# A change to a kernel

A Trainium2 kernel in raw Bass. Each change is traced through the code before it is run; then its result is given, and at the end why.

## The inputs

From the reference program:

~~~python
kernel_name = 'mk_adaln_d2_jaxref_r8_0e26ff'
~~~

The reference program's inputs, by name, type and shape:

~~~text
L0_attn_x: float32 [4, 1024, 128]
L0_attn_W_in: float32 [128, 512]
L0_attn_b_in: float32 [512]
L0_attn_conv_w: float32 [256, 1, 4]
L0_attn_conv_b: float32 [256]
L0_attn_A: float32 [256, 16]
L0_attn_C: float32 [256, 16]
L0_attn_Dp: float32 [256]
L0_attn_W_out: float32 [256, 128]
L0_attn_b_out: float32 [128]
L0_ffn_w_ln1: float32 [128]
L0_ffn_Wq: float32 [128, 1024]
L0_ffn_Wkva: float32 [128, 48]
L0_ffn_Wkvb: float32 [16, 512]
L0_ffn_Wo: float32 [1024, 128]
L0_ffn_w_ln2: float32 [128]
L0_ffn_Wgate: float32 [128, 8]
L0_ffn_expert_bias: float32 [8]
L0_ffn_Wg: float32 [8, 128, 64]
L0_ffn_Wu: float32 [8, 128, 64]
L0_ffn_Wd: float32 [8, 64, 128]
L0_ffn_sWg: float32 [1, 128, 64]
L0_ffn_sWu: float32 [1, 128, 64]
L0_ffn_sWd: float32 [1, 64, 128]
L0_c: float32 [4, 128]
L0_wmod: float32 [128, 768]
L1_attn_Wd_q_w: float32 [128, 64]
L1_attn_Wd_q_b: float32 [64]
L1_attn_Wu_q_w: float32 [64, 128]
L1_attn_Wu_q_b: float32 [128]
L1_attn_Wq_r_w: float32 [64, 128]
L1_attn_Wq_r_b: float32 [128]
L1_attn_Wk_r_w: float32 [128, 128]
L1_attn_Wk_r_b: float32 [128]
L1_attn_Wd_kv_w: float32 [128, 64]
L1_attn_Wd_kv_b: float32 [64]
L1_attn_Wu_k_w: float32 [64, 128]
L1_attn_Wu_k_b: float32 [128]
L1_attn_Wu_v_w: float32 [64, 128]
L1_attn_Wu_v_b: float32 [128]
L1_attn_Wo_w: float32 [128, 128]
L1_attn_Wo_b: float32 [128]
L1_ffn_Wr: float32 [128, 8]
L1_ffn_W1: float32 [8, 128, 512]
L1_ffn_b1: float32 [8, 512]
L1_ffn_W2: float32 [8, 512, 128]
L1_ffn_b2: float32 [8, 128]
L1_ffn_fw1: float32 [128, 512]
L1_ffn_fb1: float32 [512]
L1_ffn_fw2: float32 [512, 128]
L1_ffn_fb2: float32 [128]
L1_c: float32 [4, 128]
L1_wmod: float32 [128, 768]
~~~

## The kernel

This version passes the check below. Parts that the changes do not touch are left out, as marked.

~~~python
import numpy as np
from contextlib import ExitStack, contextmanager
import concourse.bass as bass
from concourse import mybir
F32 = mybir.dt.float32
BF16 = mybir.dt.bfloat16
ALU = mybir.AluOpType
ACT = mybir.ActivationFunctionType
AX = mybir.AxisListType
B, T, D = 4, 1024, 128
N = B * T
E = 256
NS = 16
H = 16
HG = 4
NG = H // HG
CH = 512
# ... lines 18 to 43 left out
def begin(nc, S, A):
    with stage(nc) as ctx:
        def sb(name, shape):
            return ctx.enter_context(nc.sbuf_tensor("b_" + name, shape, F32))
        def sem(name):
            return semaphore(nc, ctx, "b_" + name)
# ... lines 50 to 153 left out
def mean_rows(pe, S, ps, sq, b):
    for k in range(4):
        for c in range(2):
            h, q = 4 * (b // 2) + k, 2 * (b % 2) + c
            at = b * T + c * CH + k * 128
            last = pe.matmul(ps[32 * q:32 * q + 32, 0:128], S.mean_sel[:, h, :], sq[:, at:at + 128], start=(h == 0), stop=(h == 2 * B - 1))
    return last
def spread_rows(pe, S, ps, rows, pair):
    for k in range(4):
        for q in range(4):
            h, at = 4 * pair + k, pair * 2 * T + q * CH + k * 128
# ... lines 165 to 215 left out
def rmsnorm(nc, S, src, dst, weight, name):
    with stage(nc) as ctx:
# ... lines 218 to 220 left out
        squared, meansq, root, inverted, spread = [semaphore(nc, ctx, f"{name}_{x}") for x in
# ... lines 222 to 245 left out
def recurrent(nc, S, A):
    PAD = 3
    with ExitStack() as outer:
        xconv = outer.enter_context(nc.sbuf_tensor("xconv", [128, 2, N], F32))
        sz = outer.enter_context(nc.sbuf_tensor("sz", [128, 2, N], F32))
# ... lines 251 to 255 left out
        with stage(nc) as ctx:
            ROUNDS, TOLERANCE, STEPS = 6, 1e-5, 64
            xp = ctx.enter_context(nc.sbuf_tensor("xp", [128, 2, B, PAD + T], F32))
# ... lines 259 to 313 left out
            def _(act):
                act.wait_ge(padded, 1)
                for x in range(4 * B):
                    b, kind, m = x // 4, x // 2 % 2, x % 2
                    act.wait_ge(projected, x + 1)
                    to = sz[:, m, batch(b)] if kind else xp[:, m, b, PAD:PAD + T]
# ... lines 320 to 456 left out
def latent_weights(nc, ctx, S, A):
    def sb(name, shape):
        return ctx.enter_context(nc.sbuf_tensor("l_" + name, shape, F32))
    W = S.latent = State()
    W.Wq, W.Wk, W.Wl, W.Wvo = sb("Wq", [D, H, 64]), sb("Wk", [D, 128]), sb("Wl", [D, 16]), sb("Wvo", [128, NG, D])
    W.cos, W.sin, W.one_row, W.mask = sb("cos", [128, T]), sb("sin", [128, T]), sb("one_row", [128, 1]), sb("mask", [128, CH])
    W.sums = sb("sums", [128, 128])
    W.WqnT, W.WkvbD, W.Wo = sb("WqnT", [128, NG, D]), sb("WkvbD", [128, NG, D]), sb("Wo", [128, NG, D])
    W.loaded = semaphore(nc, ctx, "l_weights_loaded")
    W.count = 11
def load_latent_weights(sp, S, A):
    W = S.latent
    for to, x in ((W.WqnT, "Wq_nT"), (W.Wo, "Wo0")):
        sp.dma_start(to[:, :, :], A[x].rearrange("(g p) d -> p g d", p=128)).then_inc(W.loaded, 16)
    sp.dma_start(W.WkvbD[:, :, :], A["WkvbD"].rearrange("p (g d) -> p g d", g=NG)).then_inc(W.loaded, 16)
    for to, x in ((W.Wk, "WkA"), (W.Wl, "Wkv_l"), (W.cos, "cosP"), (W.sin, "sinP"), (W.one_row, "one_row"), (W.mask, "mask_wide"),
                  (W.sums, "sums_of0")):
# ... lines 474 to 480 left out
def latent_scores(nc, S, A, xn):
    R, M, KT, NGR = 16, 17, T // 128, B * NG
    NQ, NOB, NB, PR, NFIRST = 3, 6, 3, 4, 6
# ... lines 484 to 538 left out
    for n, first, last, lo, hi in edges:
        span = [n * NI + k for k in range(first, last + 1)]
        weight = [STEPS[k % NI][3] + 256 for k in span]
        total, at, share = sum(cost(u) for u in units[lo:hi]), lo, 0
# ... lines 543 to 558 left out
    with stage(nc) as ctx:
        def sb(name, shape, dt=F32):
            return ctx.enter_context(nc.sbuf_tensor("l_" + name, shape, dt))
        def sem(name):
            return semaphore(nc, ctx, "l_" + name)
        W = S.latent
        Wq, Wk, Wl, Wvo, cos, sin, one_row, mask = W.Wq, W.Wk, W.Wl, W.Wvo, W.cos, W.sin, W.one_row, W.mask
        Q = [sb(f"Q{i}", [128, 2, 2, CH]) for i in range(NQ)]
        Qh = [sb(f"Qh{i}", [128, 2, T], BF16) for i in range(2)]
        Ql = [sb(f"Ql{i}", [128, 2, T], BF16) for i in range(2)]
        K = [sb(f"K{i}", [128, T]) for i in range(2)]
# ... lines 570 to 576 left out
        inv = [sb(f"inv{i}", [128, T]) for i in range(2)]
# ... lines 578 to 581 left out
        ps_st = [ctx.enter_context(nc.psum_tensor(f"l_ps_st{i}", [128, 2, CH], F32)) for i in range(2)]
# ... lines 583 to 589 left out
        st_ready, consumed, selected, pv_done = sem("st_ready"), sem("consumed"), sem("selected"), sem("pv_done")
        m_ready, m_landed = sem("m_ready"), [sem("m_landed0"), sem("m_landed1")]
        m_turned = sem("m_turned")
        o_kept, sums_stored, flat_loaded, inverted = sem("o_kept"), sem("sums_stored"), sem("flat_loaded"), sem("inverted")
        inv_stored, inv_loaded, normed = sem("inv_stored"), sem("inv_loaded"), sem("normed")
        spread_last, normed_last, out_made = sem("spread_last"), sem("normed_last"), sem("out_made")
# ... lines 596 to 635 left out
        def _(pe):
# ... lines 637 to 719 left out
            def out_last(c, g0, g1):
                for g in range(g0, g1):
                    if g == 0:
                        pe.wait_ge(normed, 2 * (NGR - 1))
                    if g == NG - 1:
                        pe.wait_ge(normed_last, 2 * (c + 1))
                    last = pe.matmul(ps_t[:, 1 + c, :], Wvo[:, g, :], o[((B - 1) * NG + g) % NOB][:, c * CH:(c + 1) * CH],
                                     start=(g == 0), stop=(g == NG - 1))
                if g1 == NG:
                    last.then_inc(out_made, 1)
# ... lines 730 to 743 left out
            for n in range(NGR):
                for i in range(NI):
                    if i in turn_steps(n):
                        turn(turn_steps(n)[i])
                    lo, hi = emitted(n, i - 1), emitted(n, i)
# ... lines 749 to 767 left out
        def _(act):
# ... lines 769 to 793 left out
            for n in range(NGR):
                for i, (c, kt, q0, w) in enumerate(STEPS):
                    if i in turn_steps(n):
                        turned(turn_steps(n)[i])
                    for p in range(2):
                        e = 2 * (n * NI + i) + p
                        act.wait_ge(st_ready, e + 1)
                        if e >= PR:
                            act.wait_ge(pv_done, e // 2 - 1)
                        act.activation(P[e % PR][:, :, 0:w], ps_st[slot["s", n, i, p] % 2][:, :, 0:w], ACT.Exp, scale=0.125).then_inc(consumed, 1)
# ... lines 804 to 811 left out
        def _(pool):
            for b in range(B):
                pool.memset(V[b][:, :, 0:1], 1.0).then_inc(ones_set, 1)
            def rotate(u):
# ... lines 816 to 819 left out
                pool.tensor_tensor(t2[r % 2][:, :], t2[r % 2][:, :], sin[:, cols], ALU.mult).then_inc(rotated, 1)
                if units[u][0] == "q" and x >= NQ:
                    pool.wait_ge(st_ready, 2 * NI * (x - NQ + 1))
                if units[u][0] == "k" and x >= 2:
                    pool.wait_ge(st_ready, 2 * NI * NG * (x - 1))
# ... lines 825 to 832 left out
            def norm(n, c):
                cols = slice(c * CH, (c + 1) * CH)
                pool.wait_ge(inv_loaded, 16 * HG * (n + 1))
                pool.wait_ge(o_kept, 2 * n + 2)
                pool.tensor_tensor(o[n % NOB][:, cols], o[n % NOB][:, cols], inv[n % 2][:, cols], ALU.mult).then_inc(normed, 1)
            for u in range(SCORES_FROM):
                rotate(u)
            for n in range(NGR):
                for i, (c, kt, q0, w) in enumerate(STEPS):
                    if i in DIAGONAL:
                        for p in range(2):
                            e = 2 * (n * NI + i) + p
                            pool.wait_ge(consumed, slot["s", n, i, p] + 1)
# ... lines 846 to 856 left out
        def _(dve):
# ... lines 858 to 861 left out
            def take(u):
# ... lines 863 to 865 left out
                if kind == "max":
                    _, n, qt, p, lo, w = unit
                    for a in range(2):
                        ps = ps_t[:, (t + a) % NB, 0:w]
                        to = m_half[:, lo // CH, a, p, qt:qt + 1]
                        dve.wait_ge(tile_ready, t + a + 1)
                        if lo + w == (qt + 1) * 128:
                            dve.tensor_tensor_reduce(out=masked[(t + a) % NB][:, 0:w], in0=ps, in1=mask[:, CH - w:CH], scale=-1.0, scalar=-NEG,
                                                     op0=ALU.add, op1=ALU.min, accum_out=to).then_inc(tile_freed, 1)
                        else:
                            dve.tensor_reduce(to, ps, AX.X, ALU.max, negate=True).then_inc(tile_freed, 1)
# ... lines 877 to 900 left out
            def invert(n):
                dve.wait_ge(flat_loaded, 16 * (n + 1))
                dve.reciprocal(flat[n % 2][:, :], flat[n % 2][:, :]).then_inc(inverted, 1)
# ... lines 904 to 908 left out
            def divide_last(c):
                n, cols = NGR - 1, slice(c * CH, (c + 1) * CH)
                dve.wait_ge(spread_last, c + 1)
                if c == 0:
                    dve.wait_ge(normed, 2 * (NGR - 2))
                dve.reciprocal(inv[n % 2][:, cols], ps_t[:, 0, :]).then_inc(normed_last, 1)
                dve.wait_ge(normed_last, 2 * c + 1)
                dve.tensor_tensor(o[n % NOB][:, cols], o[n % NOB][:, cols], inv[n % 2][:, cols], ALU.mult).then_inc(normed_last, 1)
            def add_last(c):
                cols = batch(B - 1, c)
                dve.wait_ge(out_made, c + 1)
# ... lines 920 to 933 left out
            divide_last(1)
            add_last(1)
def head_weights(nc, ctx, S, A):
    def sb(name, shape):
# ... lines 938 to 944 stand in the diff
def load_head_weights(sp, S, A):
    W = S.head
    for to, x in ((W.Wd[:, 0, :], "Wd_q"), (W.Wd[:, 1, :], "Wd_kv"), (W.bd[0:64, :], "bd_q"), (W.bd[64:128, :], "bd_kv"),
# ... lines 948 to 954 stand in the diff
    D6 = 8 * len(QP)
# ... lines 956 to 962 stand in the diff
        for k, (x, c) in enumerate(PROJECT):
            AT[(b - 1) * NG + k // 4, (1, 3, 9, 11)[k % 4]] = (x, b, c)
    for b in range(B - 1):
        AT[(b + 1) * NG + 2, 2] = ("out", b, 0)
# ... lines 967 to 977 left out
    item = {x: k for k, x in enumerate(order)}
    sums1 = nc.dram_tensor("sums1", [NGR, HG, T], F32).ap()
    inv1 = nc.dram_tensor("inverse_sums1", [NGR, HG, T], F32).ap()
    with stage(nc) as ctx:
        def sb(name, shape, dt=F32):
            return ctx.enter_context(nc.sbuf_tensor("h_" + name, shape, dt))
        def sem(name):
            return semaphore(nc, ctx, "h_" + name)
        W = S.head
        Wd, bd, Wk, Wo, bv = W.Wd, W.bd, W.Wk, W.Wo, W.bv
        G = S.heads
        ct, a_, Q, K, V, loads = G.ct, G.a, G.Q, G.K, G.V, G.loads
# ... lines 990 to 995 stand in the diff
        moved = sb("moved", [D, T])
        m_half = sb("m_half", [128, 2, HG, KT])
        m_neg = [sb(f"m_neg{c}", [128, HG, KT // 2]) for c in range(2)]
        m_rest = [sb(f"m_rest{c}", [128, HG, KT // 2]) for c in range(2)]
        m_parts = [sb(f"m_parts{c}", [128, HG, MP, KT // 2], BF16) for c in range(2)]
        m_row = [sb(f"m_row{c}", [HG * MP * KT // 2, 128], BF16) for c in range(2)]
        ps_st = [ctx.enter_context(nc.psum_tensor(f"h_ps_st{i}", [128, 2, CH], F32)) for i in range(2)]
        ps_max = ctx.enter_context(nc.psum_tensor("h_ps_max", [128, NB, CH], F32))
        ps_o = ctx.enter_context(nc.psum_tensor("h_ps_o", [128, CH], F32))
        cleared, bias_made = sem("cleared"), sem("bias_made")
        st_ready, consumed, pv_done, queries_made = sem("st_ready"), sem("consumed"), sem("pv_done"), sem("queries_made")
        mixed, squared, row_inverted, shifted = [sem(x) for x in ("mixed", "squared", "row_inverted", "shifted")]
        max_ready, reduced, m_made, m_chain, m_split, m_turned = [
            sem(x) for x in ("max_ready", "reduced", "m_made", "m_chain", "m_split", "m_turned")]
        spread_last, normed_last, out_made, moved_last = [sem(x) for x in ("spread_last", "normed_last", "out_made", "moved_last")]
# ... lines 1011 to 1016 stand in the diff
            def load(n):
                if n >= NBUF:
                    sp.wait_ge(pv_done, (n - NBUF + 1) * NI)
                load_part(sp, S, n, 1)
                load_part(sp, S, n, 0)
            def place_maxima(n, c):
                sp.wait_ge(consumed, item["turn", 2 * n + c] + 1)
                for j in range(HG):
                    lo, count = 64 * (j % 2) + D6, MP * KT // 2
                    sp.dma_start(Q[n % NBUF][lo:lo + MP, j // 2, c * CH:(c + 1) * CH].rearrange("x (k c) -> x k c", c=128),
                                 m_row[c][j * count:(j + 1) * count, :]).then_inc(m_landed[c], 16)
# ... lines 1028 to 1033 stand in the diff
                sp.dma_start(flat[n % 2][:, :], sums1[n].rearrange("j (x t) -> (j x) t", x=32)).then_inc(flat_loaded, 16)
            def spread_sums(n):
# ... lines 1036 to 1045 stand in the diff
                    fetch_sums(n - 1)
                place_maxima(n, 1)
                if n % NG < 2 and n // NG + 1 < B:
                    sp.wait_ge(consumed, item[("ka", "x")[n % NG], n // NG + 1, 1] + 1)
# ... lines 1050 to 1052 left out
                if n % NG == 1 and n // NG + 1 < B:
                    keep_parts(sp, S, n // NG + 1, 1, mixed, n // NG * MIX + MIX // 2)
                if n % NG == 2 and n // NG + 1 < B:
                    keep_parts(sp, S, n // NG + 1, 0, mixed, n // NG * MIX + MIX)
# ... lines 1057 to 1061 left out
        def _(pe):
            def free_slot(x):
                if x >= 2:
                    pe.wait_ge(consumed, x - 1)
                return ps_st[x % 2]
            def product(key):
                kind, b, c = key
                to = free_slot(item[key])[:, :, :].rearrange("p a c -> p (a c)")
                if kind == "ka" and b >= 2:
                    pe.wait_ge(shifted, b - 1)
                if kind == "ct":
                    last = pe.matmul(to[:, 0:CH], Wd[:, :, :].rearrange("d x i -> d (x i)"), S.hT[:, batch(b, c)], start=True, stop=True)
                elif kind == "ka":
                    last = pe.matmul(to[:, 0:CH], Wk[:, :], S.hT[:, batch(b, c)], start=True, stop=True)
                elif kind == "x":
                    pe.wait_ge(consumed, item["ct", b, c] + 1)
                    last = keys_beside_queries(pe, S, to, c)
# ... lines 1079 to 1094 stand in the diff
                if u == 0:
                    pe.wait_ge(loads[n % NBUF], 16 * NLOAD * (n // NBUF + 1))
                qt, p, lo = u // 4, (u // 2) % 2, (u % 2) * CH
                t = 2 * (n * NPAIR + u)
                if t + 2 > NB:
                    pe.wait_ge(reduced, t + 2 - NB)
                for a in range(2):
                    rows = slice(64 * a, 64 * a + D6)
                    pe.matmul(ps_max[:, (t + a) % NB, :], Q[n % NBUF][rows, p, qt * 128:(qt + 1) * 128],
                              K[n % NBUF][rows, p, lo:lo + CH], start=True, stop=True).then_inc(max_ready, 1)
            def turn(h):
                to = free_slot(item["turn", h])
# ... lines 1107 to 1109 left out
            def scores(n, i, p):
                c, kt = i // KT, i % KT
                to = free_slot(item["s", n, i, p])
                if kt == 0 and p == 0:
                    pe.wait_ge(m_landed[c], 16 * HG * (n + 1))
# ... lines 1115 to 1118 left out
                last.then_inc(st_ready, 1)
            def values(n, i):
                kt, b, g = i % KT, n // NG, n % NG
                pe.wait_ge(consumed, item["s", n, i, 1] + 1)
                if kt == 0 and (n or i):
                    pe.wait_ge(o_kept, 2 * n + i // KT)
# ... lines 1125 to 1128 left out
            def normalise(kind, b):
                to = free_slot(item[kind, b])[:, :, :].rearrange("p a c -> p (a c)")
                if kind == "center":
                    last = center_batch(pe, S, to, b)
                elif kind == "rows":
                    pe.wait_ge(squared, b - 1)
                    last = batch_rows(pe, S, to, sq[b % 2])
                else:
                    pe.wait_ge(row_inverted, b - 1)
                    last = batch_spread(pe, S, to, rows[b % 2])
                last.then_inc(st_ready, 1)
            def spread_last_sums(c):
                pe.wait_ge(o_kept, 2 * (NGR - 1) + c + 1)
                if c == 0:
                    pe.wait_ge(reduced, 2 * NPAIR * NGR)
                else:
# ... lines 1145 to 1164 stand in the diff
                if u in NORM_AT:
                    normalise(*NORM_AT[u])
            turn(0)
            for u in range(HALF, HALF + LEAD):
                maxima(0, u)
            for n in range(NGR):
                for i in range(NI):
                    if i in TURNS and 2 * n + 1 + TURNS.index(i) < 2 * NGR:
                        turn(2 * n + 1 + TURNS.index(i))
                    s, key = 2 * i + HALF + LEAD, AT.get((n, i))
# ... lines 1175 to 1177 left out
                        maxima(n + s // NPAIR, s % NPAIR)
                    scores(n, i, 1)
                    if not follows:
                        maxima(n + s // NPAIR, s % NPAIR)
# ... lines 1182 to 1201 stand in the diff
                kind, b, c = key
                x, cols = item[key], slice(c * CH, (c + 1) * CH)
                ps = ps_st[x % 2][:, :, :].rearrange("p a c -> p (a c)")
                act.wait_ge(st_ready, sum(k[0] != "turn" for k in order[:x]) + 1)
                if b >= 2 and kind in ("ka", "x", "y"):
                    act.wait_ge(mixed, MIX * (b - 1))
                if kind == "ct":
                    act.activation(ct[:, cols], ps[:, 0:CH], ACT.Identity, bias=bd[:, 0:1]).then_inc(consumed, 1)
                elif kind == "ka":
                    act.activation(a_[1][:, cols], ps[:, 0:CH], ACT.Identity, bias=S.vec("Wk_r_b")).then_inc(consumed, 1)
                elif kind == "x":
                    move_keys_queries(act, S, ps, c, consumed)
                elif kind == "y":
                    act.wait_ge(queries_made, 2 * (b - 1) + c + 1)
                    move_values_queries(act, S, ps, b, c, consumed)
                else:
                    if b:
                        act.wait_ge(joined, 2 * b)
                    act.activation(moved[:, cols], ps[:, 0:CH], ACT.Identity, bias=bo[:, b:b + 1], scale=S.mod[:, 1, 2, b:b + 1]).then_inc(consumed, 1)
            def turned(h):
                act.wait_ge(m_turned, h + 1)
                if h >= 2:
                    act.wait_ge(m_landed[h % 2], 16 * HG * (h // 2))
                act.activation(m_row[h % 2][:, :], ps_st[item["turn", h] % 2][0:HG * MP * KT // 2, 0, 0:64].bitcast(BF16), ACT.Identity)\
                   .then_inc(consumed, 1)
# ... lines 1227 to 1233 stand in the diff
                if c == 0:
                    act.wait_ge(joined, 2 * (B - 1))
                act.wait_ge(out_made, c + 1)
                act.activation(moved[:, cols], ps_max[:, 1 + c, :], ACT.Identity, bias=bo[:, B - 1:B], scale=S.mod[:, 1, 2, B - 1:B])\
                   .then_inc(moved_last, 1)
            act.wait_ge(W.loaded, 16 * W.count)
            for kind, b in NORM:
                ps = ps_st[item[kind, b] % 2][:, :, :].rearrange("p a c -> p (a c)")
                if kind == "spread":
                    act.wait_ge(consumed, item[kind, b] + 1)
                    act.activation(S.hT[:, batch(b)], S.hT[:, batch(b)], ACT.Identity, bias=S.mod[:, 1, 0, b:b + 1]).then_inc(shifted, 1)
                    continue
                act.wait_ge(st_ready, item[kind, b] + 1)
                if kind == "center":
                    act.activation(xc[b % 2][:, :], ps, ACT.Identity).then_inc(consumed, 1)
                    act.wait_ge(consumed, item[kind, b] + 1)
                    act.activation(sq[b % 2][:, :], xc[b % 2][:, :], ACT.Square).then_inc(squared, 1)
                else:
                    act.activation(rows[b % 2][0:64, :], ps[0:64, 0:128], ACT.Sqrt, bias=S.eps[0:64, 0:1]).then_inc(consumed, 1)
            turned(0)
            for n in range(NGR):
                for i in range(NI):
                    if i in TURNS and 2 * n + 1 + TURNS.index(i) < 2 * NGR:
                        turned(2 * n + 1 + TURNS.index(i))
                    for p in range(2):
                        e, x = 2 * (n * NI + i) + p, item["s", n, i, p]
                        act.wait_ge(st_ready, sum(k[0] != "turn" for k in order[:x]) + 1)
                        if e >= PR:
                            act.wait_ge(pv_done, e // 2 - 1)
                        act.activation(P[e % PR][:, :, :], ps_st[x % 2][:, :, :], ACT.Exp, scale=1.0 / 12.0).then_inc(consumed, 1)
# ... lines 1264 to 1268 left out
                        evict(AT[n, i])
                    if n == NGR - 1 and i == NI - 1:
                        move_last(0)
            keep(NGR - 1, 1)
# ... lines 1273 to 1283 stand in the diff
                    pool.tensor_tensor(S.xT[:, batch(b, c)], S.xT[:, batch(b, c)], moved[:, c * CH:(c + 1) * CH], ALU.add)\
                        .then_inc(joined, 1)
            def split(h):
                neg, rest, part = m_neg[h % 2], m_rest[h % 2], m_parts[h % 2]
# ... lines 1288 to 1295 left out
                pool.wait_ge(m_chain, 3 * h + 3)
                pool.tensor_tensor(part[:, :, 2, :], rest[:, :, :], part[:, :, 1, :], ALU.subtract).then_inc(m_split, 1)
            split(0)
            for n in range(NGR):
# ... lines 1300 to 1308 stand in the diff
                if n % NG == 0 and b < B:
                    mix_turn(pool, S, b, 1, mixed, (b - 1) * MIX)
                if n % NG == 1 and b < B:
                    pool.wait_ge(consumed, item["x", b, 1] + 1)
                    mix_split(pool, S, b, 1, mixed, (b - 1) * MIX)
                if n + 1 < NGR:
                    split(2 * n + 2)
                if n % NG == 1 and b < B:
# ... lines 1317 to 1323 stand in the diff
            dve.wait_ge(W.loaded, 16 * W.count)
            dve.wait_ge(bias_made, 1)
            dve.tensor_tensor(bo[:, 0:1], ps_max[:, 0, 0:1], S.vec("Wo_b"), ALU.add).then_inc(cleared, 1)
            dve.wait_ge(cleared, 2)
            dve.tensor_scalar(bo[:, :], S.mod[:, 1, 2, :], bo[:, 0:1], None, ALU.mult).then_inc(cleared, 1)
            def invert(n):
                dve.wait_ge(flat_loaded, 16 * (n + 1))
                dve.reciprocal(flat[n % 2][:, :], flat[n % 2][:, :]).then_inc(inverted, 1)
            def normalise(kind, b):
                if kind == "rows":
                    dve.wait_ge(consumed, item[kind, b] + 1)
                    dve.reciprocal(rows[b % 2][0:64, :], rows[b % 2][0:64, :]).then_inc(row_inverted, 1)
                elif kind == "spread":
                    dve.wait_ge(st_ready, item[kind, b] + 1)
                    dve.scalar_tensor_tensor(out=S.hT[:, batch(b)], in0=xc[b % 2][:, :], scalar=S.mod[:, 1, 1, b:b + 1],
                                             in1=ps_st[item[kind, b] % 2][:, :, :].rearrange("p a c -> p (a c)"),
                                             op0=ALU.mult, op1=ALU.mult).then_inc(consumed, 1)
            def settle(n, c):
                h, tiles = 2 * n + c, slice(c * KT // 2, (c + 1) * KT // 2)
                dve.wait_ge(reduced, 2 * NPAIR * n + 2 * HALF * (c + 1))
                if h >= 2:
                    dve.wait_ge(m_split, h - 1)
                dve.tensor_tensor(m_neg[c][:, :, :], m_half[:, 0, :, tiles], m_half[:, 1, :, tiles], ALU.min).then_inc(m_made, 1)
            def divide_last(c):
# ... lines 1348 to 1357 stand in the diff
            for n in range(NGR):
                for u in range(NPAIR):
                    qt, p, half = u // 4, (u // 2) % 2, u % 2
                    if n >= 2 and u == INVERT_AT:
                        invert(n - 2)
                    for a in range(2):
                        t = 2 * (n * NPAIR + u) + a
                        dve.wait_ge(max_ready, t + 1)
                        dve.tensor_reduce(m_half[:, half, 2 * p + a, qt:qt + 1], ps_max[:, t % NB, :], AX.X, ALU.max, negate=True)\
# ... lines 1367 to 1376 left out
CAP = 320
NT = N // 128
X = 8
def route(nc, S, A, src, comb):
    name = "r0_"
    with stage(nc) as ctx:
        def sb(n, shape, dt=F32):
            return ctx.enter_context(nc.sbuf_tensor(name + n, shape, dt))
        def sem(n):
            return semaphore(nc, ctx, name + n)
        Wg, bias, number = sb("W", [D, X]), sb("bias", [128, X]), sb("number", [128, X])
# ... lines 1388 to 1395 left out
        loaded, made, chain, diff, exped, weighed, turned, kept = [
            sem(x) for x in ("loaded", "made", "chain", "diff", "exped", "weighed", "turned", "kept")]
        block = ctx.enter_context(nc.Block())
        NLOAD = 3
        @block.sync
        def _(sp):
            sp.dma_start(Wg[:, :], A["Wgate"]).then_inc(loaded, 16)
            sp.dma_start(number[:, :], A["number"].partition_broadcast(128)).then_inc(loaded, 16)
            sp.dma_start(bias[:, :], A["gate_b"].partition_broadcast(128)).then_inc(loaded, 16)
# ... lines 1405 to 1412 left out
        def _(pe):
            pe.wait_ge(loaded, 16 * NLOAD)
# ... lines 1415 to 1432 left out
        def _(dve):
# ... lines 1434 to 1443 left out
            dve.wait_ge(loaded, 16 * NLOAD)
# ... lines 1445 to 1469 left out
def head_state(nc, ctx, S):
    def sb(name, shape, dt=F32):
        return ctx.enter_context(nc.sbuf_tensor("h_" + name, shape, dt))
    G = S.heads = State()
    G.KT, G.NBUF, G.MIX = T // 128, 4, 16
# ... lines 1475 to 1480 left out
    G.ones_set, G.q_stored, G.k_stored = [semaphore(nc, ctx, "h_" + x) for x in ("ones_set", "q_stored", "k_stored")]
    G.loads = [semaphore(nc, ctx, f"h_loads{i}") for i in range(G.NBUF)]
    G.swapped = [semaphore(nc, ctx, f"h_swapped{i}") for i in range(2)]
    G.q1 = nc.dram_tensor("q1_parts", [B, 3, 128, T], BF16).ap()
    G.k1 = nc.dram_tensor("k1_parts", [B, 3, 128, T], BF16).ap()
def swap_rows(eng, S, u):
    G = S.heads
    for k in range(4):
        eng.dma_start(G.b[u][k:128:4, :], G.a[u][k ^ 2:128:4, :]).then_inc(G.swapped[u], 16)
def mix_turn(eng, S, b, u, done, base):
    G, W = S.heads, S.head
    a, t = G.a[u], G.b[u]
    at = base + (1 - u) * (G.MIX // 2)
    eng.wait_ge(G.swapped[u], 64 * (b + 1))
    eng.tensor_tensor(a[:, :], a[:, :], W.cos[:, :], ALU.mult).then_inc(done, 1)
# ... lines 1496 to 1498 left out
def mix_split(eng, S, b, u, done, base):
    G = S.heads
    a, w, parts = G.a[u], G.u[u], G.parts[u]
    at = base + (1 - u) * (G.MIX // 2)
# ... lines 1503 to 1514 left out
def keep_parts(eng, S, b, u, done, count):
    G = S.heads
    eng.wait_ge(done, count)
    eng.dma_start((G.q1, G.k1)[u][b].rearrange("n p t -> p n t"), G.parts[u][:, :, :]).then_inc((G.q_stored, G.k_stored)[u], 16)
def load_part(eng, S, n, u):
    G = S.heads
    eng.wait_ge((G.q_stored, G.k_stored)[u], 16 * (n // NG + 1))
    src, to = (G.q1, G.k1)[u][n // NG], (G.Q, G.K)[u][n % G.NBUF]
# ... lines 1523 to 1530 left out
    G, W, cols = S.heads, S.head, slice(c * CH, (c + 1) * CH)
# ... lines 1532 to 1534 left out
    G, W, cols = S.heads, S.head, slice(c * CH, (c + 1) * CH)
    pe.matmul(ps[:, CH:2 * CH], W.Wu[:, 1, :], G.ct[0:64, cols], start=True, stop=True).then_inc(queries_made, 1)
    for t in range(4):
        last = pe.matmul(ps[:, t * 128:(t + 1) * 128], G.ct[64:128, c * CH + t * 128:c * CH + (t + 1) * 128], W.Wkv[64:128, 1, :],
                         start=True, stop=True)
    return last
def move_keys_queries(act, S, ps, c, freed):
    G, cols = S.heads, slice(c * CH, (c + 1) * CH)
# ... lines 1543 to 1545 left out
    G, cols = S.heads, slice(c * CH, (c + 1) * CH)
# ... lines 1547 to 1550 left out
        last = pe.matmul(ps[:, c * CH:(c + 1) * CH], S.center[:, :], S.xT[:, batch(b, c)], start=True, stop=True)
# ... lines 1552 to 1564 left out
def gated_weights(nc, ctx, S):
    NP = X // 2 + 1
    def sb(name, shape, dt=F32):
        return ctx.enter_context(nc.sbuf_tensor("g_" + name, shape, dt))
    W = S.gated = State()
    W.Wg, W.Wu, W.Wd = sb("Wg", [D, NP, 128]), sb("Wu", [D, NP, 128]), sb("Wd", [128, NP, D])
    W.pick = sb("pick", [3 * X, NP - 1, 128])
    W.loaded, W.padded = semaphore(nc, ctx, "g_loaded"), semaphore(nc, ctx, "g_padded")
def load_gated_weights(sp, S, A):
    W, NP = S.gated, X // 2 + 1
    for to, x in ((W.Wg, "Wg"), (W.Wu, "Wu")):
        sp.dma_start(to[:, 0:NP - 1, :].rearrange("p n (a i) -> p (n a) i", a=2), A[x].rearrange("e d i -> d e i")).then_inc(W.loaded, 16)
    sp.dma_start(W.Wd[:, 0:NP - 1, :], A["Wd"].rearrange("(n a) i d -> (a i) n d", a=2)).then_inc(W.loaded, 16)
    for to, x in ((W.Wg[:, NP - 1, 0:64], "sWg"), (W.Wu[:, NP - 1, 0:64], "sWu"), (W.Wd[0:64, NP - 1, :], "sWd")):
        sp.dma_start(to, A[x][0]).then_inc(W.loaded, 16)
    sp.dma_start(W.pick[:, :, :], A["pick_e"].rearrange("e (n p) -> e n p", p=128)).then_inc(W.loaded, 16)
def gated_experts(nc, S, A, xn, comb):
    NC = N // CH
    NP = X // 2 + 1
    STEPS = NC * NP
    W, G, HW = S.gated, S.heads, S.head
    shift, scale = 0, 1
    guests = []
    for b in range(2):
        at = (2 * b + 2) * NP
# ... lines 1590 to 1595 left out
    for at, x, b in guests:
        calls.setdefault(at, []).append((x, b))
    with stage(nc) as ctx:
        def sb(name, shape, dt=F32):
            return ctx.enter_context(nc.sbuf_tensor("g_" + name, shape, dt))
        def sem(name):
            return semaphore(nc, ctx, "g_" + name)
# ... lines 1603 to 1807 left out
def capacity_weights(nc, ctx, S):
    def sb(name, shape):
        return ctx.enter_context(nc.sbuf_tensor("c_" + name, shape, F32))
    W = S.capacity = State()
    W.W1, W.W2 = sb("W1", [D, X + 1, 4, 128]), sb("W2", [128, X + 1, 4, D])
    W.Wr, W.b2, W.table = sb("Wr", [D, X]), sb("b2", [128, X, D]), sb("table", [128, 2 * X + 3 * 128 + X * CAP // 128 + 1])
    W.loaded, W.fb_loaded, W.experts_loaded = [semaphore(nc, ctx, "c_" + x) for x in ("loaded", "fb_loaded", "experts_loaded")]
def load_capacity_weights(sp, S, A):
    W = S.capacity
# ... lines 1817 to 1824 left out
def capacity_experts(nc, S, A):
    F, NC, KN = 4, N // CH, 2 * NT
    SLOTS = X * CAP
    ST, NBLK, NV, NEARLY = SLOTS // 128, 8, 5, 6
# ... lines 1829 to 1833 left out
    ITEMS = [("fb", c) for c in range(NEARLY)] + [("e", e) for e in range(X)] + [("fb", c) for c in range(NEARLY, NC)]
    item = {x: k for k, x in enumerate(ITEMS)}
    x_rows = nc.dram_tensor("x_rows", [N, D], F32).ap()
    f_mask = nc.dram_tensor("f_mask", [1, N], BF16).ap()
    with stage(nc) as ctx:
        def sb(name, shape, dt=F32):
            return ctx.enter_context(nc.sbuf_tensor("c_" + name, shape, dt))
        def psum(name):
            return ctx.enter_context(nc.psum_tensor("c_" + name, [128, CH], F32))
        def sem(name):
            return semaphore(nc, ctx, "c_" + name)
        C = S.capacity
        W1, W2, Wr, b2, table, loaded, fb_loaded, experts_loaded = C.W1, C.W2, C.Wr, C.b2, C.table, C.loaded, C.fb_loaded, C.experts_loaded
# ... lines 1847 to 1850 left out
        G = rows[:, 0:ST * D].rearrange("p (j d) -> p j d", d=D)
# ... lines 1852 to 1865 left out
        inv, d, big, g, z, wslot = sb("inv", [128, NV, ST]), sb("d", [128, ST]), sb("big", [128, ST]), sb("g", [128, ST]), sb("z", [128, ST]), sb("wslot", [128, ST])
# ... lines 1867 to 1875 left out
        mask_made, mask_stored, mask_loaded, bias_made = [sem(x) for x in ("mask_made", "mask_stored", "mask_loaded", "bias_made")]
# ... lines 1877 to 2084 left out
        def _(dve):
# ... lines 2086 to 2164 left out
            def keep_x(e):
                lo = (TILES[e][0] * 128) % (10 * 128)
                if e >= 4:
                    dve.wait_ge(up_done, 2 * item["e", e - 2] + 2)
# ... lines 2169 to 2171 left out
            def weigh(e):
# ... lines 2173 to 2175 left out
                for i, (j, lo, hi) in enumerate(PIECES[e]):
                    if made >= 4:
                        dve.wait_ge(y_made, made - 3)
                    dve.tensor_tensor_reduce(out=Y[lo:hi, j, :], in0=ps_y[k % 2][lo:hi, i * D:(i + 1) * D], in1=b2[lo:hi, e, :], scale=wslot[lo:hi, j:j + 1],
                                             scalar=0.0, op0=ALU.add, op1=ALU.add, accum_out=junk[made % 4][lo:hi, :]).then_inc(y_made, 1)
# ... lines 2181 to 2247 left out
def layout(i):
# ... lines 2249 to 2252 left out
    def beside(*a):
        return np.concatenate(a, axis=-1).astype(np.float32)
    def paired(a):
        return a.reshape(-1, NG, 2, 2, 8).transpose(0, 1, 3, 4, 2).reshape(a.shape)
# ... lines 2257 to 2267 left out
    a = {
        "xT": i["L0_attn_x"].reshape(N, D).T, "c0T": i["L0_c"].T, "c1T": i["L1_c"].T,
        "wmod0": i["L0_wmod"], "wmod1": i["L1_wmod"],
        "vecs": np.concatenate([v[n] for n in VEC], axis=1),
        "W_in": i["L0_attn_W_in"], "A": i["L0_attn_A"], "CT": i["L0_attn_C"].T, "W_out": i["L0_attn_W_out"],
        "Wq_nT": grouped(Wq, 0, 32).T, "Wq_r": grouped(Wq, 32, 64),
        "Wkv_l": Wkva[:, 0:16], "WkA": np.tile(beside(np.zeros((D, 1)), Wkva[:, 0:16], np.zeros((D, 15)), Wkva[:, 16:48]), (1, 2)),
        "WkvbD": np.stack([np.concatenate([beside(np.zeros((32, 32 * j + 1)), i["L0_ffn_Wkvb"][:, (g * HG + j) * 32:(g * HG + j + 1) * 32].T,
                                                  np.zeros((32, 111 - 32 * j))) for j in range(HG)]) for g in range(NG)], axis=1).reshape(128, NG * D),
        "Wo0": i["L0_ffn_Wo"].reshape(H, 64, D)[:, 0:32].reshape(H * 32, D),
        "Wgate": i["L0_ffn_Wgate"], "gate_b": i["L0_ffn_expert_bias"].reshape(1, 8),
        "Wg": i["L0_ffn_Wg"], "Wu": i["L0_ffn_Wu"], "Wd": i["L0_ffn_Wd"],
        "sWg": i["L0_ffn_sWg"], "sWu": i["L0_ffn_sWu"], "sWd": i["L0_ffn_sWd"],
# ... lines 2281 to 2288 stand in the diff
    a.update(constants())
    return a
def constants():
    t = np.arange(T, dtype=np.float32)
    f0 = (1.0 / np.float32(100000.0) ** (np.arange(0, 32, 2, dtype=np.float32) / np.float32(32))).astype(np.float32)
    a0 = np.outer(t, f0).astype(np.float32)
    f1 = (np.float32(10000.0) ** (np.float32(-2.0) * np.arange(64, dtype=np.float32)) / np.float32(64)).astype(np.float32)
    a1 = (t[:, None] * f1[None, :]).astype(np.float32)
    sign = np.tile(np.array([-1.0, 1.0], np.float32), 64)[:, None]
    def paired(a):
        return a.reshape(NG, 2, 2, 8, -1).transpose(0, 2, 3, 1, 4).reshape(a.shape)
    def rows(x):
        x = np.repeat(x.T, 2, axis=0)
        return np.tile(x, (128 // x.shape[0], 1)).astype(np.float32)
    q = np.arange(128)
    c = {
                "pick_e": (np.arange(X * 64)[None, :] // 64 == np.arange(3 * X)[:, None] % X),
        "number": np.arange(X)[None, :],
        "dispatch": np.concatenate([np.tile(np.concatenate([np.arange(X), np.arange(X) * CAP + CAP]), (128, 1)), -1.0 * (q[:, None] < q[None, :]),
                                    np.tile(np.arange(128), (128, 1)), np.repeat(q[:, None] + 128 * np.arange(2)[None, :], N // 128, axis=1),
                                    np.tile(np.arange(N // 128) + 1, (128, 2)),
# ... lines 2310 to 2324 left out
    arrays, A = {}, {}
    for name, a in layout(inputs).items():
        arrays["in_" + name] = a
        A[name] = nc.dram_tensor("in_" + name, a.shape, mybir.dt.from_np(a.dtype), kind="ExternalInput").ap()
# ... lines 2329 to 2332 left out
~~~

## The check

Each version is built for the chip and then run in the instruction-level simulator with its race detector on. The run must end, and the outputs must be finite and agree with the reference within bounds. A version can fail by a data race, a semaphore race, a deadlock, NaN or inf, wrong values, a read of memory that it has not written, or a refusal by the build. The simulator fills memory that was never written with NaN and refuses most reads of bytes that still belong to an earlier tile.

## Change 1, to the kernel above

~~~diff
--- before.py
+++ after.py
@@ -938,7 +938,7 @@
         return ctx.enter_context(nc.sbuf_tensor("h_" + name, shape, F32))
     W = S.head = State()
     W.Wd, W.bd, W.Wu, W.Wk, W.Wkv = sb("Wd", [D, 2, 64]), sb("bd", [128, 1]), sb("Wu", [64, 2, D]), sb("Wk", [D, D]), sb("Wkv", [128, 2, D])
-    W.Wo, W.bv, W.cos, W.sin = sb("Wo", [128, NG, D]), sb("bv", [128, NG]), sb("cos", [128, T]), sb("sin", [128, T])
+    W.Wo, W.bv, W.cos, W.sin = sb("Wo", [128, 2, D]), sb("bv", [128, 1]), sb("cos", [128, T]), sb("sin", [128, T])
     W.sums = sb("sums", [128, 128])
     W.loaded = semaphore(nc, ctx, "h_weights_loaded")
     W.count = 14
@@ -948,7 +948,7 @@
                   (W.Wu[:, 0, :], "Wq_r1"), (W.Wu[:, 1, :], "Wu_q"), (W.Wk[:, :], "Wk_r1"), (W.Wkv[64:128, 0, :], "Wu_k"), (W.Wkv[64:128, 1, :], "Wu_v"), (W.bv[:, :], "bvG"),
                   (W.cos[:, :], "cos1"), (W.sin[:, :], "sin1"), (W.sums[:, :], "sums_of")):
         sp.dma_start(to, A[x]).then_inc(W.loaded, 16)
-    sp.dma_start(W.Wo[:, :, :], A["WoG1"].rearrange("p (g d) -> p g d", g=NG)).then_inc(W.loaded, 16)
+    sp.dma_start(W.Wo[:, :, :], A["WoG1"].rearrange("p (g d) -> p g d", g=2)).then_inc(W.loaded, 16)
 def head_attention(nc, S, A):
     M, KT, NGR, MP = 9, T // 128, B * NG, 3
     QP, KP = (0, 0, 0, 1, 1, 2), (0, 1, 2, 0, 1, 0)
@@ -956,7 +956,7 @@
     NI, NPAIR = 2 * KT, KT * HG
     HALF = NPAIR // 2
     LEAD, TURNS, INVERT_AT = 8, (6, 14), 8
-    NB, PR, NBUF, NOB, NLOAD, MIX = 3, 4, 4, 7, 12, 16
+    NB, PR, NBUF, NOB, NLOAD, MIX = 3, 4, 4, 4, 12, 16
     PROJECT = [(x, c) for x in ("ka", "ct", "x", "y") for c in range(2)]
     AT = {}
     for b in range(1, B):
@@ -990,6 +990,7 @@
         bo = sb("bo", [D, B])
         P = [sb(f"P{i}", [128, 2, CH]) for i in range(PR)]
         o = [sb(f"o{i}", [128, T]) for i in range(NOB)]
+        packed = [sb(f"packed{i}", [128, T]) for i in range(2)]
         inv = [sb(f"inv{i}", [128, T]) for i in range(2)]
         xc, sq, rows = o[NOB - 2:], inv, [sb(f"rows{b}", [D, 128]) for b in range(2)]
         flat = [sb(f"flat{i}", [128, HG * T // 128]) for i in range(2)]
@@ -1011,6 +1012,7 @@
         m_landed = [sem("m_landed0"), sem("m_landed1")]
         o_kept, sums_stored, flat_loaded, inverted = sem("o_kept"), sem("sums_stored"), sem("flat_loaded"), sem("inverted")
         inv_stored, inv_loaded, normed, joined = sem("inv_stored"), sem("inv_loaded"), sem("normed"), sem("joined")
+        o_packed = sem("o_packed")
         block = ctx.enter_context(nc.Block())
         @block.sync
         def _(sp):
@@ -1028,6 +1030,11 @@
             def fetch_sums(n):
                 sp.wait_ge(o_kept, 2 * n + 2)
                 sp.dma_start(sums1[n], o[n % NOB][8:128:32, :]).then_inc(sums_stored, 16)
+                if n >= 2 * NG:
+                    sp.wait_ge(consumed, item["out", n // NG - 2, 1] + 1)
+                for j in range(HG):
+                    at = 32 * (n % NG) + 8 * j
+                    sp.dma_start(packed[n // NG % 2][at:at + 8, :], o[n % NOB][32 * j:32 * j + 8, :]).then_inc(o_packed, 16)
                 sp.wait_ge(sums_stored, 16 * (n + 1))
                 if n >= 2:
                     sp.wait_ge(inv_stored, 16 * (n - 1))
@@ -1036,10 +1043,11 @@
                 sp.wait_ge(inverted, n + 1)
                 sp.dma_start(inv1[n].rearrange("j (x t) -> (j x) t", x=32), flat[n % 2][:, :]).then_inc(inv_stored, 16)
                 sp.wait_ge(inv_stored, 16 * (n + 1))
-                if n >= 2:
-                    sp.wait_ge(normed, 2 * (n - 1))
+                if n >= 2 * NG:
+                    sp.wait_ge(normed, 2 * (n // NG - 1))
                 for j in range(HG):
-                    sp.dma_start(inv[n % 2][32 * j:32 * j + 32, :], inv1[n, j].partition_broadcast(32)).then_inc(inv_loaded, 16)
+                    at = 32 * (n % NG) + 8 * j
+                    sp.dma_start(inv[n // NG % 2][at:at + 8, :], inv1[n, j].partition_broadcast(8)).then_inc(inv_loaded, 16)
             place_maxima(0, 0)
             for n in range(NGR):
                 if n:
@@ -1079,16 +1087,11 @@
                 else:
                     last = values_beside_queries(pe, S, to, c, queries_made)
                 last.then_inc(st_ready, 1)
-            def output(key, g0, g1):
+            def output(key):
                 _, b, c = key
-                if g0 == 0:
-                    free_slot(item[key])
-                    pe.wait_ge(normed, 2 * NG * (b + 1))
-                for g in range(g0, g1):
-                    last = pe.matmul(ps_st[item[key] % 2][:, 0, :], Wo[:, g, :], o[(b * NG + g) % NOB][:, c * CH:(c + 1) * CH],
-                                     start=(g == 0), stop=(g == NG - 1))
-                if g1 == NG:
-                    last.then_inc(st_ready, 1)
+                to = free_slot(item[key])
+                pe.wait_ge(normed, 2 * (b + 1))
+                pe.matmul(to[:, 0, :], Wo[:, 0, :], packed[b % 2][:, c * CH:(c + 1) * CH], start=True, stop=True).then_inc(st_ready, 1)
             def maxima(n, u):
                 if n >= NGR:
                     return
@@ -1145,20 +1148,16 @@
                     pe.wait_ge(normed_last, 2)
                 pe.matmul(ps_max[:, 0, :], W.sums[:, :], o[(NGR - 1) % NOB][:, c * CH:(c + 1) * CH], start=True, stop=True)\
                   .then_inc(spread_last, 1)
-            def out_last(c, g0, g1):
-                for g in range(g0, g1):
-                    n = (B - 1) * NG + g
-                    if g == 0:
-                        pe.wait_ge(normed, 2 * (NGR - 1))
-                    if g == NG - 1:
-                        pe.wait_ge(normed_last, 2 * (c + 1))
-                    last = pe.matmul(ps_max[:, 1 + c, :], Wo[:, g, :], o[n % NOB][:, c * CH:(c + 1) * CH], start=(g == 0), stop=(g == NG - 1))
-                if g1 == NG:
-                    last.then_inc(out_made, 1)
+            def out_last(c, last):
+                cols = slice(c * CH, (c + 1) * CH)
+                if last:
+                    pe.wait_ge(normed_last, 2 * (c + 1))
+                    pe.matmul(ps_max[:, 1 + c, :], Wo[:, 1, :], o[(NGR - 1) % NOB][:, cols], start=False, stop=True).then_inc(out_made, 1)
+                else:
+                    pe.wait_ge(normed, 2 * B)
+                    pe.matmul(ps_max[:, 1 + c, :], Wo[0:96, 0, :], packed[(B - 1) % 2][0:96, cols], start=True, stop=False)
             pe.wait_ge(W.loaded, 16 * W.count)
-            for g in range(NG):
-                last = pe.matmul(ps_max[:, 0, 0:1], Wo[:, g, :], bv[:, g:g + 1], start=(g == 0), stop=(g == NG - 1))
-            last.then_inc(bias_made, 1)
+            pe.matmul(ps_max[:, 0, 0:1], Wo[:, 0, :], bv[:, 0:1], start=True, stop=True).then_inc(bias_made, 1)
             pe.wait_ge(cleared, 1 + 2)
             for u in range(HALF):
                 maxima(0, u)
@@ -1182,20 +1181,19 @@
                     if n + i:
                         values(n if i else n - 1, (i - 1) % NI)
                     if key and key[0] == "out":
-                        output(key, 0, NG // 2)
+                        output(key)
                     elif key:
                         product(key)
                     maxima(n + (s + 1) // NPAIR, (s + 1) % NPAIR)
-                    if key and key[0] == "out":
-                        output(key, NG // 2, NG)
                     if n == NGR - 1 and i == KT + 1:
                         spread_last_sums(0)
                     if n == NGR - 1 and i == NI - 3:
-                        out_last(0, 0, NG)
+                        out_last(0, False)
+                        out_last(0, True)
             values(NGR - 1, NI - 1)
-            out_last(1, 0, 1)
+            out_last(1, False)
             spread_last_sums(1)
-            out_last(1, 1, NG)
+            out_last(1, True)
         @block.scalar
         def _(act):
             def evict(key):
@@ -1227,7 +1225,8 @@
             def keep(n, c):
                 act.wait_ge(pv_done, n * NI + (c + 1) * KT)
                 if n >= NOB:
-                    act.wait_ge(consumed, item["out", (n - NOB) // NG, 1] + 1)
+                    act.wait_ge(o_packed, 16 * HG * (n - NOB + 1))
+                    act.wait_ge(sums_stored, 16 * (n - NOB + 1))
                 act.activation(o[n % NOB][:, c * CH:(c + 1) * CH], ps_o[:, :], ACT.Identity).then_inc(o_kept, 1)
             def move_last(c):
                 cols = slice(c * CH, (c + 1) * CH)
@@ -1273,11 +1272,12 @@
             move_last(1)
         @block.gpsimd
         def _(pool):
-            def norm(n, c):
-                cols = slice(c * CH, (c + 1) * CH)
-                pool.wait_ge(inv_loaded, 16 * HG * (n + 1))
-                pool.wait_ge(o_kept, 2 * n + 2)
-                pool.tensor_tensor(o[n % NOB][:, cols], o[n % NOB][:, cols], inv[n % 2][:, cols], ALU.mult).then_inc(normed, 1)
+            def norm(b, c):
+                cols, hi = slice(c * CH, (c + 1) * CH), 128 if b < B - 1 else 96
+                groups = hi // 32 + NG * b
+                pool.wait_ge(inv_loaded, 16 * HG * groups)
+                pool.wait_ge(o_packed, 16 * HG * groups)
+                pool.tensor_tensor(packed[b % 2][0:hi, cols], packed[b % 2][0:hi, cols], inv[b % 2][0:hi, cols], ALU.mult).then_inc(normed, 1)
             def join(b):
                 for c in range(2):
                     pool.wait_ge(consumed, item["out", b, c] + 1)
@@ -1300,9 +1300,9 @@
                 b = n // NG + 1
                 if n % NG == 2 and b < B:
                     mix_split(pool, S, b, 0, mixed, (b - 1) * MIX)
-                if n >= 2:
+                if n % NG == 1 and n > NG:
                     for c in range(2):
-                        norm(n - 2, c)
+                        norm(n // NG - 1, c)
                 split(2 * n + 1)
                 if n % NG == 3 and n >= 2 * NG - 1:
                     join(n // NG - 1)
@@ -1317,7 +1317,7 @@
                     mix_turn(pool, S, b, 0, mixed, (b - 1) * MIX)
                     pool.wait_ge(consumed, item["y", b, 1] + 1)
             for c in range(2):
-                norm(NGR - 2, c)
+                norm(B - 1, c)
         @block.vector
         def _(dve):
             dve.memset(ps_o[:, :], 0.0).then_inc(cleared, 1)
@@ -1348,10 +1348,10 @@
                 n, cols = NGR - 1, slice(c * CH, (c + 1) * CH)
                 dve.wait_ge(spread_last, c + 1)
                 if c == 0:
-                    dve.wait_ge(normed, 2 * (NGR - 2))
-                dve.reciprocal(inv[n % 2][:, cols], ps_max[:, 0, :]).then_inc(normed_last, 1)
+                    dve.wait_ge(normed, 2 * (B - 1))
+                dve.reciprocal(inv[B % 2][:, cols], ps_max[:, 0, :]).then_inc(normed_last, 1)
                 dve.wait_ge(normed_last, 2 * c + 1)
-                dve.tensor_tensor(o[n % NOB][:, cols], o[n % NOB][:, cols], inv[n % 2][:, cols], ALU.mult).then_inc(normed_last, 1)
+                dve.tensor_tensor(o[n % NOB][:, cols], o[n % NOB][:, cols], inv[B % 2][:, cols], ALU.mult).then_inc(normed_last, 1)
             def join_last(c):
                 dve.wait_ge(moved_last, c + 1)
                 dve.tensor_tensor(S.xT[:, batch(B - 1, c)], S.xT[:, batch(B - 1, c)], moved[:, c * CH:(c + 1) * CH], ALU.add)
@@ -2281,8 +2281,8 @@
         "Wd_q": i["L1_attn_Wd_q_w"], "Wd_kv": i["L1_attn_Wd_kv_w"], "bd_q": i["L1_attn_Wd_q_b"].reshape(64, 1),
         "bd_kv": i["L1_attn_Wd_kv_b"].reshape(64, 1), "Wu_q": paired(i["L1_attn_Wu_q_w"]), "Wq_r1": paired(i["L1_attn_Wq_r_w"]),
         "Wk_r1": paired(i["L1_attn_Wk_r_w"]),
-        "Wu_k": paired(i["L1_attn_Wu_k_w"]), "Wu_v": i["L1_attn_Wu_v_w"], "bvG": beside(i["L1_attn_Wu_v_b"].reshape(NG, HG, 8), np.zeros((NG, HG, 24))).reshape(NG, 128).T,
-        "WoG1": beside(i["L1_attn_Wo_w"].reshape(NG, HG, 8 * D), np.zeros((NG, HG, 24 * D))).reshape(NG, 128, D).transpose(1, 0, 2).reshape(128, NG * D), "Wr": i["L1_ffn_Wr"], "b2": i["L1_ffn_b2"].reshape(1, X * D), "W1": i["L1_ffn_W1"], "W2": i["L1_ffn_W2"],
+        "Wu_k": paired(i["L1_attn_Wu_k_w"]), "Wu_v": i["L1_attn_Wu_v_w"], "bvG": i["L1_attn_Wu_v_b"].reshape(D, 1),
+        "WoG1": beside(i["L1_attn_Wo_w"], beside(i["L1_attn_Wo_w"][96:].reshape(HG, 8 * D), np.zeros((HG, 24 * D))).reshape(128, D)), "Wr": i["L1_ffn_Wr"], "b2": i["L1_ffn_b2"].reshape(1, X * D), "W1": i["L1_ffn_W1"], "W2": i["L1_ffn_W2"],
         "fw1": i["L1_ffn_fw1"], "fw2": i["L1_ffn_fw2"],
     }
     a = {n: np.ascontiguousarray(x) for n, x in a.items()}
~~~

### Trace

1. Hunks in order.
- `Wo` becomes [128, 2, D], `bv` [128, 1]; their loads and host layouts follow.
- `NOB` goes 7 to 4, and `xc` becomes o[2], o[3].
- New: two `packed` tiles and the semaphore `o_packed`.
- `fetch_sums` adds four SBUF-to-SBUF DMAs per group; `spread_sums` writes 8-row strips of `inv[n // NG % 2]`.
- `output` becomes one matmul; `out_last` becomes a K=96 part and a last-group part; the bias is one matmul.
- `keep` waits on `o_packed` and `sums_stored` instead of `consumed`.
- `norm` runs per batch on `packed`; `divide_last` uses inv[0].

2. Layout. "WoG1" is `beside(Wo_w, ...)`. The second half takes rows 96..127 as (4, 8*D), pads by 24*D and reshapes to [128, 128], so row 32j+d holds Wo row 96+8j+d. The whole is [128, 256], and `g=2` fits. Packed row 32*(n%4)+8j+d equals 8*head+d, which is Wo row order. `bvG` is [128, 1] for `bv[:, :]`. In the last group, zero weights meet the sums row and the padding of o[3]. `dve.memset(ps_o[:, :], 0.0)` supports the padding being finite. The values agree.

3. Aliases of `xc` and `sq`. Does the centring data in o[2], o[3] meet `keep(2, ...)`? ACT does all of `for kind, b in NORM` before the n loop, and its spread case waits `consumed >= item[kind, b] + 1`, which the DVE increments after reading `xc`. So `keep` comes later. `sq` is `inv`: PE reads it in `batch_rows`, ACT waits on that st_ready, and the first inv load follows `o_kept`. Both aliases are ordered.

4. Rows of `packed` and `inv`. For b=0 groups 0..3 fill rows 0..127 of packed[0] and inv[0]; b=3 fills 0..95 from groups 12..14, and `hi` is 96. `groups` is 4, 8, 12, then 3+12=15. Pool and PE read only written rows. Operands start at partition 0, Pool touches SBUF only, and the SBUF-to-SBUF copies are plain.

5. Reuse of `packed`. `fetch_sums(8)` rewrites packed[0] after `consumed >= item["out", 0, 1] + 1`, which follows PE's read. `fetch_sums(12)` waits for out of b=1. Reuse of `inv`: `spread_sums(8)` waits normed >= 2, both halves of norm(0); n=12 waits 4, norm(1). `divide_last` writes inv[0] after normed >= 6, so norm(2) has read it. These close.

6. Progress. Pool calls norm at n=5, 9, 13 for b=0, 1, 2, then norm(3). norm(0) needs spread(3), the same group that the removed `norm(n - 2, c)` needed at n=5. PE's output for b=0 is placed at n=6 and waits normed >= 2. `keep(4)` needs fetch(0), issued by SP at its n=1 trip. No cycle appears in the printed lines. The order of the calls around `fetch_sums(n - 1)` in SP's loop is partly left out.

7. PSUM. `out_last(1, False)` opens bank 2 with start=True; `spread_last_sums(1)` writes bank 0; `out_last(1, True)` adds to bank 2 with start=False. For c=0 the two parts are adjacent on bank 1. `reduced >= 2 * NPAIR * NGR`, waited in `spread_last_sums(0)`, clears the maxima first. The accumulation is sound.

8. `inv_loaded` as a count. Waits are now once per batch: 256 at Pool n=5. Could spread(4) add to it first? If SP does spread(n-1) at the end of trip n, spread(4) belongs to trip 5, after `place_maxima(5, 1)`. That waits on the turn fed by split(11), which Pool issues after norm(0). Only the 16 wanted DMAs can then have incremented. The removed per-group waits leave no hole here.

9. `sums_stored` as a count. SP itself does `sp.wait_ge(sums_stored, 16 * (n + 1))` before the next fetch, so each threshold seen by `keep` belongs to one DMA.

10. `o_packed` as a count. The question: does anything wait on it between groups? Each `fetch_sums(n)` issues four DMAs, `.then_inc(o_packed, 16)`, total 64. The only waits are in `keep` (ACT) and `norm` (Pool). SP never waits on it. `keep` has it only under `if n >= NOB`, so the first wait is keep(4): `act.wait_ge(o_packed, 16 * HG * (4 - 4 + 1))`, that is 64.

Before keep(4), SP may have issued fetch(0) to fetch(3), up to 256 increments. fetch(1) needs o_kept 4 and the sums and inverse traffic, all on other semaphores. None of it waits on `o_packed`. So, by the count alone, 64 can be reached with, for example, three DMAs of group 0 and one of group 1.

11. Does queue order repair this? All are issued by SP, one HWDGE row. The Trainium skill's DMA page says completion is not FIFO per issuing engine, and that two DMAs in flight on one semaphore let a wait pass on the later one's increments. An 8-partition copy may use fewer engines than 16, and the sequencer writes the remaining increments at once, which makes the mixing easier. Queue order gives these increments no order.

12. Middle and last trips. keep(5) waits 128 while up to fetch(4) may be issued. norm(0) waits 256, yet fetch(4), in SP trip 5 before `place_maxima(5, 1)`, needs only o_kept 10, which keep(4) gives after its ambiguous 64. So norm(0) can be met by group 4's increments too. Only norm(3), with 960 of 960, is exact if fetch(14) is the last call.

13. Consequence. If the wait of 64 is met by mixed increments, keep(4) overwrites o[0] while a group-0 copy still reads `o[0][32 * j:32 * j + 8, :]`. The bytes then race as well, but only because the count does not name its DMAs; the semaphore fault precedes it. `m_landed`, split by parity, and `loads`, one per buffer, avoid that ambiguity; `o_packed` is one semaphore for all groups.

14. Weighing. Layout, row coverage, PSUM order, `inv` reuse and progress hold. The standing fault is `o_packed`: a threshold in the middle of a stream of concurrent DMAs, first at keep(4). Actual values would probably be right on most schedules, so a failure would come from the race check as a semaphore race. The doubt is whether that check regards DMAs of one queue as ordered. The forecast is a semaphore race at the `o_packed` waits.

Verdict before the run: it fails with a semaphore race (chance of passing: 33 in 100).

### Result

The version failed with a semaphore race.

~~~text
SemaphoreRace: Activation (I-19531) waits for semaphore $142 h_o_packed >= 64, which can be met by SP (I-13683) (incremented it to 16), SP (I-13684) (incremented it to 32), SP (I-13685) (incremented it to 48), SP (I-13686) (incremented it to 64) and also by SP (I-13812) (incremented it to 208), SP (I-13813) (incremented it to 224), SP (I-13814) (incremented it to 240), SP (I-13815) (incremented it to 256): on hardware the wait may pass after either.
~~~

## Trying a fix

Step 10 found it: Activation's wait for `h_o_packed >= 64` is `keep(4)`. SP's 16 to 64 are group 0's four copies, while 208 to 256 are group 3's, issued with nothing awaiting group 0. Step 12's `norm` waits share the slip; one SP wait per group mends both.

~~~diff
--- before.py
+++ after.py
@@ -1036,4 +1036,5 @@
                     at = 32 * (n % NG) + 8 * j
                     sp.dma_start(packed[n // NG % 2][at:at + 8, :], o[n % NOB][32 * j:32 * j + 8, :]).then_inc(o_packed, 16)
+                sp.wait_ge(o_packed, 16 * HG * (n + 1))
                 sp.wait_ge(sums_stored, 16 * (n + 1))
                 if n >= 2:
~~~

After group n, SP waits for 64 * (n + 1), the full total issued so far, so every later increment follows the counted ones and each wait in `keep` and `norm` names whole groups. SP waits only for its own copies, already issued, so no cycle arises, and no space is added. The remaining risk is a second fault that the first hid, most likely at `inv_loaded`, though `place_maxima(5, 1)` appears to order it. Chance of passing: 86 in 100.

The patched version passed the check.

The run confirms that `fetch_sums` now orders each group's increments after the previous groups' full total; the patched version was not run on a chip. The patch cures the fault. It gives up overlap: SP waits before it loads `flat`, while a wait just before the next group's copies would also do. The forecast's remark on `inv_loaded` rested on left-out lines of SP's loop; the pass reported no race there.

## Why change 1 failed

The rule comes from the message and from the Trainium skill's DMA page: copies issued by one engine need not complete in order, and a wait on a semaphore shared by copies in flight can pass on the later ones' increments. Before the change no such copies existed, and `keep` waited on `consumed` for the output of the old batch.

The trace in hindsight. The forecast was right, and step 10 decided it. Its example of three copies from group 0 and one from group 1 is not the case that the message lists, which sets all four copies of group 0 beside all four of group 3. The doubt in step 14, whether copies of one queue count as ordered, is settled for the increments of these copies: they do not. Step 13 says more than the count shows. SP issues the load of `flat[0]` after group 0's copies, and the DVE waits for it in `invert(0)`. In a ring that both use, the load's writes come after the copies' reads, so the overwrite of `o[0]` does not follow from the ambiguous count alone. Step 12 says `norm(0)`'s 256 could also be met by group 4; the message does not name that pair, and the patched version closes it, since SP there waits for 256 before it issues group 4. Steps 6 and 8 rested partly on left-out lines of SP's loop, step 8 through an explicit "If"; step 12's claim about `norm(3)` rested on another "if".

To carry over. When a change adds DMAs that increment one semaphore group after group, check each wait on an intermediate count: every increment that it does not count must be ordered after the wait, or after the increments that it counts. A wait of the issuing engine between groups gives this, and separate semaphores can avoid the question; issue from one queue does not order the increments.
